# A change to a kernel

A Trainium2 kernel in Tile. Each change is traced through the code before it is run; then its result is given, and at the end why.

## The inputs

From the reference program:

~~~python
kernel_name = 'mk_decoder_preln_d1_seqx_r4_683c66'
~~~

The reference program's inputs, by name, type and shape:

~~~text
x: float32 [32, 128, 256]
ctx_1024: float32 [32, 128, 256]
L0_attn_Wq: float32 [256, 256]
L0_attn_bq: float32 [256]
L0_attn_Wk: float32 [256, 256]
L0_attn_bk: float32 [256]
L0_attn_Wv: float32 [256, 256]
L0_attn_bv: float32 [256]
L0_attn_Wo: float32 [256, 256]
L0_attn_bo: float32 [256]
L0_xattn_Wq: float32 [256, 256]
L0_xattn_Wk: float32 [256, 256]
L0_xattn_Wv: float32 [256, 256]
L0_ffn_w1_w: float32 [1024, 256]
L0_ffn_w1_s: float32 [1024]
L0_ffn_w2_w: float32 [1024, 256]
L0_ffn_w2_s: float32 [1024]
L0_ffn_h1_w: float32 [1024, 1024]
L0_ffn_h1_s: float32 [1024]
L0_ffn_h2_w: float32 [1024, 1024]
L0_ffn_h2_s: float32 [1024]
L0_ffn_w3_w: float32 [256, 1024]
L0_ffn_w3_s: float32 [256]
~~~

## The kernel

This version passes the check below. Lines that stand in the diff are not repeated here, as marked.

~~~python
from contextlib import ExitStack
import concourse.bass as bass
import concourse.tile as tile
from concourse import mybir
from concourse.bass import ts
# ... lines 6 to 11 stand in the diff
AX = mybir.AxisListType
PSUM = bass.MemoryType.PSUM
P = 128
B, S, D = 32, 128, 256
H, HD = 16, 16
HID = 1024
DC = D // P
HC = HID // P
# ... lines 20 to 29 stand in the diff
    + [(4, k, D) for k in range(HC)]
)
QK_SCALE = 0.25
@with_exitstack
def decoder_block_kernel(
    ctx: ExitStack,
    tc: tile.TileContext,
    x: bass.AP,
    ctxT: bass.AP,
    wattn: bass.AP,
    w1T: bass.AP,
    w2T: bass.AP,
    h1T: bass.AP,
    h2T: bass.AP,
    w3T: bass.AP,
    cols: bass.AP,
    rows: bass.AP,
    out: bass.AP,
):
    nc = tc.nc
    const = ctx.enter_context(tc.tile_pool(name="const", bufs=1))
    xpool = ctx.enter_context(tc.tile_pool(name="xpool", bufs=1))
    small = ctx.enter_context(tc.tile_pool(name="small", bufs=4))
    ident = const.tile([P, P], F32, name="ident")
# ... lines 54 to 125 stand in the diff
        nc.sync.dma_start(
            out=stage[:, :width], in_=(w1T, w2T, h1T, h2T, w3T)[which][ts(k, P), :]
        )
        high = dst[:, k, :]
        nc.gpsimd.tensor_copy(high, stage[:, :width])
        nc.vector.scalar_tensor_tensor(
# ... lines 132 to 177 stand in the diff
                rden.unsqueeze(2).to_broadcast([P, H, HD]),
# ... lines 179 to 314 stand in the diff
            high = hid.tile([P, TB], F32R, tag="high", name=f"{name}h", bufs=16)
            low = hid.tile([P, TB], F32R, tag="low", name=f"{name}l", bufs=16)
# ... lines 317 to 322 stand in the diff
                for part in range(2):
                    nc.tensor.matmul(
                        pp,
                        lhsT=w[:, k, ts(c, P)],
                        rhs=parts[part],
                        start=(k == 0 and part == 0),
                        stop=(k == len(src) - 1 and part == 1),
                    )
            return pp
        def gelu_layer(w, src, c_scale):
            res = []
            for c in range(HC):
                t = hid.tile([P, TB], F32, tag="h", name="hg", bufs=3)
                nc.scalar.activation(
                    t, hidden(w, src, c), AF.Gelu, scale=col[:, c_scale + c : c_scale + c + 1]
                )
# ... lines 339 to 346 stand in the diff
                nc.scalar.activation(
                    sil, hidden(W1, xs3, c), AF.Silu, scale=col[:, C_W1 + c : C_W1 + c + 1]
                )
                t = hid.tile([P, TB], F32, tag="h", name="hs", bufs=3)
                nc.vector.scalar_tensor_tensor(
                    t, hidden(W2, xs3, c), col[:, C_W2 + c : C_W2 + c + 1], sil, ALU.mult, ALU.mult
                )
                h.append(split(t, "s"))
            h = gelu_layer(H1, h, C_H1)
            h = gelu_layer(H2, h, C_H2)
            for j in range(NB):
                b = blk * NB + j
                py = ps_f.tile([P, TB], F32, tag="mm", name="py")
                for k in range(HC):
                    for part in range(2):
                        nc.tensor.matmul(
                            py[:, :D],
                            lhsT=h[k][part][:, ts(j, S)],
                            rhs=W3[:, k, :],
                            start=(k == 0 and part == 0),
                            stop=(k == HC - 1 and part == 1),
                        )
                y = hid.tile([P, D], F32, tag="y", name="y", bufs=2)
                nc.vector.tensor_tensor(y, py[:, :D], row[:, 2, :], ALU.mult)
                nc.gpsimd.tensor_tensor(y, y, batch(b), ALU.add)
                nc.sync.dma_start(out=out[b], in_=y)
        count = small.tile([P, 1], F32, tag="count", name="count", bufs=1)
        nc.vector.tensor_reduce(count, flags, AX.X, ALU.add)
        ones = small.tile([P, 1], F32, tag="ones", name="ones", bufs=1)
        nc.gpsimd.memset(ones, 1.0)
        pc = ps_f.tile([P, TB], F32, tag="mm", name="pc")
        nc.tensor.matmul(pc[0:1, 0:1], lhsT=count, rhs=ones, start=True, stop=True)
        inexact = const.tile([1, 1], mybir.dt.int32, name="inexact")
        nc.vector.tensor_scalar(inexact, pc[0:1, 0:1], 0.0, None, ALU.is_gt)
    n_inexact = nc.values_load(
        inexact[0:1, 0:1], min_val=0, max_val=1, skip_runtime_bounds_check_because="it is 0 or 1"
    )
    with tc.If(n_inexact > 0):
        with tc.tile_pool(name="wg", bufs=1) as wg, tc.tile_pool(name="hig", bufs=2) as hig, tc.tile_pool(
            name="ps_g", bufs=8, space=PSUM
        ) as ps_g:
            full = []
            for w in (w1T, w2T, h1T, h2T, w3T):
                t = wg.tile([P, w.shape[0] // P, w.shape[1]], F32, name=f"G{len(full)}")
                nc.sync.dma_start(out=t, in_=w.rearrange("(c p) o -> p c o", p=P))
                full.append(t)
            def product(w, src, c):
                pp = ps_g.tile([P, TB], F32, tag="mm", name="pg")
                for k, t in enumerate(src):
                    nc.tensor.matmul(
                        pp[:, :S], lhsT=w[:, k, ts(c, P)], rhs=t, start=(k == 0), stop=(k == len(src) - 1)
                    )
                return pp[:, :S]
            def layer(make):
                res = []
                for c in range(HC):
                    t = hig.tile([P, S], F32, tag="gh", name="gh", bufs=20)
                    make(t, c)
                    res.append(t)
                return res
# ... lines 407 to 413 stand in the diff
                    pt = ps_g.tile([P, TB], F32, tag="mm", name="gpt")
                    nc.tensor.transpose(pt[:, :S], xn[:, ts(c, P)], ident)
                    t = hig.tile([P, S], F32, tag="xT", name="gxT", bufs=4)
                    nc.scalar.copy(t, pt[:, :S])
                    h.append(t)
                def gated(t, c):
                    sil = hig.tile([P, S], F32, tag="gs", name="gs")
                    nc.scalar.activation(
                        sil, product(full[0], h, c), AF.Silu, scale=col[:, C_W1 + c : C_W1 + c + 1]
                    )
                    nc.vector.scalar_tensor_tensor(
                        t, product(full[1], h, c), col[:, C_W2 + c : C_W2 + c + 1], sil, ALU.mult, ALU.mult
                    )
                h = layer(gated)
                for w, c_scale in ((full[2], C_H1), (full[3], C_H2)):
                    h = layer(
                        lambda t, c: nc.scalar.activation(
                            t, product(w, h, c), AF.Gelu, scale=col[:, c_scale + c : c_scale + c + 1]
                        )
                    )
                py = ps_g.tile([P, TB], F32, tag="mm", name="pgy")
                for k in range(HC):
                    nc.tensor.matmul(
                        py[:, :D], lhsT=h[k], rhs=full[4][:, k, :], start=(k == 0), stop=(k == HC - 1)
                    )
                y = hig.tile([P, D], F32, tag="gy", name="gy")
                nc.vector.tensor_tensor(y, py[:, :D], row[:, 2, :], ALU.mult)
                nc.gpsimd.tensor_tensor(y, y, batch(b), ALU.add)
                nc.sync.dma_start(out=out[b], in_=y)
def kernel(**inputs):
    import numpy as np
    import concourse.bacc as bacc
    from concourse.bass_utils import run_bass_kernel_spmd as run
    a = {k: np.asarray(v) for k, v in inputs.items()}
    def columns(v):
        return v.reshape(-1, P).T
# ... lines 450 to 461 stand in the diff
                )
            ]
        ),
        "w1T": a["L0_ffn_w1_w"].T,
        "w2T": a["L0_ffn_w2_w"].T,
        "h1T": a["L0_ffn_h1_w"].T,
        "h2T": a["L0_ffn_h2_w"].T,
        "w3T": a["L0_ffn_w3_w"].T,
# ... lines 470 to 476 stand in the diff
                )
            ],
            axis=1,
        ),
        "rows": np.stack([a["L0_attn_bv"], a["L0_attn_bo"], a["L0_ffn_w3_s"]]),
    }
    nc = bacc.Bacc("TRN2", target_bir_lowering=False, num_devices=1)
    ins, args = {}, []
    for name, v in arrays.items():
        v = np.ascontiguousarray(v)
        ins[f"in_{name}_dram"] = v
        args.append(
            nc.dram_tensor(f"in_{name}_dram", v.shape, mybir.dt.from_np(v.dtype), kind="ExternalInput").ap()
        )
    args.append(nc.dram_tensor("out_0_dram", (B, S, D), F32, kind="ExternalOutput").ap())
    with tile.TileContext(nc) as tc:
        decoder_block_kernel(tc, *args)
    r = run(nc, [ins], core_ids=[0])
    return r.results[0]["out_0_dram"]
~~~

## The check

Each version is built for the chip and then run in the instruction-level simulator with its race detector on. The run must end, and the outputs must be finite and agree with the reference within bounds. A version can fail by a data race, a semaphore race, a deadlock, NaN or inf, wrong values, a read of memory that it has not written, or a refusal by the build. The simulator fills memory that was never written with NaN and refuses most reads of bytes that still belong to an earlier tile. Tile gives a tile its slot at its first write; tiles of one tag take their slots in the order in which the code first writes them, while other ready work may be reordered; a deadlock over slots is found when the kernel is built. The race detector takes semaphore waits and drains, with what follows from them, as order. Queue order serves between TensorE's matmuls and transposes, except in the row-tile case below; on another engine it does not order a compute instruction's write after an earlier compute instruction's read, whatever the distance. It also counts as data races, when nothing orders them, two engines on one PSUM bank and 32-partition quadrant, reads included; two matmuls from different row tiles of one tiling mode into one bank and quadrant; and two Pool instructions in which different Q7 cores both read or both write the same 16 partitions, the cores being counted from each operand's start partition. A wait on an engine's compute instruction covers its earlier compute instructions. Most reads of SBUF or PSUM bytes last written under another tensor's name are refused, padding included.

## Change 1, to the kernel above

~~~diff
--- before.py
+++ after.py
@@ -6,6 +6,7 @@
 from concourse.masks import make_identity, make_upper_triangular
 from concourse._compat import with_exitstack
 F32 = mybir.dt.float32
+I32 = mybir.dt.int32
 F32R = mybir.dt.float32r
 AF = mybir.ActivationFunctionType
 ALU = mybir.AluOpType
@@ -20,10 +21,13 @@
 NB = 4
 TB = NB * S
 NBLK = B // NB
+NPAIR = B // 2
+SKEW = 3
 G = 4
-VW = HD + 1
+VW = 2 * HD
 LN_EPS = 1e-5
 ATTN_EPS = 1e-6
+RSQRT_SEED = 1597463007.0
 FFN_SLICES = (
     [(m, k, HID) for m in (0, 1) for k in range(DC)]
     + [(m, k, HID) for m in (2, 3) for k in range(HC)]
@@ -54,72 +58,20 @@
     make_identity(nc, ident)
     causal = const.tile([P, P], F32, name="causal")
     make_upper_triangular(nc, causal, val=1.0, diag=True)
-    eps = const.tile([P, 1], F32, name="eps")
-    nc.gpsimd.memset(eps, LN_EPS)
     col = const.tile([P, cols.shape[1]], F32, name="col")
     nc.scalar.dma_start(out=col, in_=cols)
     C_PAR, C_PARS, C_BQ, C_BK, C_W1, C_W2, C_H1, C_H2 = 0, 2, 4, 6, 8, 16, 24, 32
     row = const.tile([P, 3, D], F32, name="row")
     nc.scalar.dma_start(out=row, in_=rows.partition_broadcast(P))
-    xs = [xpool.tile([P, NB, D], F32, tag=f"x{n}", name=f"x{n}") for n in range(NBLK)]
+    xs = [xpool.tile([P, 2, D], F32, tag=f"x{n}", name=f"x{n}") for n in range(NPAIR)]
     def batch(b):
-        return xs[b // NB][:, b % NB, :]
-    def stats(mv, b):
-        st = small.tile([P, 6], F32, tag="st", name="st")
-        nc.vector.bn_stats(out=st, in_=batch(b))
-        nc.vector.bn_aggr(out=mv[:, b, :], in_=st)
-    def inverse_deviation(mv, rstd, b0, b1):
-        nc.scalar.activation(rstd[:, b0:b1], mv[:, b0:b1, 1], AF.Sqrt, bias=eps)
-        nc.vector.reciprocal(rstd[:, b0:b1], rstd[:, b0:b1])
-    def normed(ln, mv, rstd, blk):
-        xns = []
-        for j in range(NB):
-            b = blk * NB + j
-            xn = ln.tile([P, D], F32, tag="xn", name="xn", bufs=4)
-            nc.vector.tensor_scalar(
-                xn, batch(b), mv[:, b, 0:1], rstd[:, b : b + 1], ALU.subtract, ALU.mult
-            )
-            xns.append(xn)
-        return xns
-    def transposed(ps, xns, c):
-        pt = ps.tile([P, TB], F32, tag="mm", name="pt")
-        for j in range(NB):
-            nc.tensor.transpose(pt[:, ts(j, S)], xns[j][:, ts(c, P)], ident)
-        return pt
-    def normed_transposed(ps, ln, mv, rstd, blk):
-        xnT = ln.tile([P, DC, TB], F32, tag="xnT", name="xnT")
-        xns = normed(ln, mv, rstd, blk)
-        for c in range(DC):
-            nc.scalar.copy(xnT[:, c, :], transposed(ps, xns, c))
-        return xnT
-    def project(ps, w, src, c):
-        pp = ps.tile([P, TB], F32, tag="mm", name="pp")
-        for d in range(DC):
-            nc.tensor.matmul(
-                pp, lhsT=w[:, d, ts(c, P)], rhs=src[:, d, :], start=(d == 0), stop=(d == DC - 1)
-            )
-        return pp
-    def token_major(ps, w, src, j):
-        pp = ps.tile([P, TB], F32, tag="mm", name="pv")
-        for d in range(DC):
-            nc.tensor.matmul(
-                pp[:, :D], lhsT=src[:, d, ts(j, S)], rhs=w[:, d, :], start=(d == 0), stop=(d == DC - 1)
-            )
-        return pp[:, :D]
-    def slot(h):
-        c, g, e = h // 8, (h % 8) // 2, h % 2
-        return g, 2 * c + e
-    mv1 = const.tile([P, B, 2], F32, name="mv1")
-    rstd1 = const.tile([P, B], F32, name="rstd1")
-    mv2 = const.tile([P, B, 2], F32, name="mv2")
-    rstd2 = const.tile([P, B], F32, name="rstd2")
-    mv3 = const.tile([P, B, 2], F32, name="mv3")
-    rstd3 = const.tile([P, B], F32, name="rstd3")
-    W1, W2, H1 = (
-        const.tile([P, w.shape[0] // P, w.shape[1]], F32R, name=n)
-        for n, w in (("W1", w1T), ("W2", w2T), ("H1", h1T))
+        return xs[b // 2][:, b % 2, :]
+    W1, W2 = (
+        const.tile([P, w.shape[0] // P, w.shape[1]], F32R, name=n) for n, w in (("W1", w1T), ("W2", w2T))
     )
     flags = const.tile([P, len(FFN_SLICES)], F32, name="flags")
+    nmean3 = const.tile([P, B], F32, name="nmean3")
+    rstd3 = const.tile([P, B], F32, name="rstd3")
     def load_exact(stages, n, dst):
         which, k, width = FFN_SLICES[n]
         stage = stages.tile([P, HID], F32, tag="stage", name="stage")
@@ -132,46 +84,138 @@
             stage[:, :width], stage[:, :width], 1.0, high.bitcast(F32), ALU.mult, ALU.not_equal,
             accum_out=flags[:, n : n + 1],
         )
-    with tc.tile_pool(name="wa", bufs=1) as wa, tc.tile_pool(name="ln", bufs=2) as ln, tc.tile_pool(
-        name="stages", bufs=2
-    ) as stages, tc.tile_pool(
-        name="qk", bufs=2
-    ) as qkp, tc.tile_pool(name="att", bufs=2) as att, tc.tile_pool(
-        name="ps_mm", bufs=4, space=PSUM
-    ) as ps_mm, tc.tile_pool(name="ps_sc", bufs=1, space=PSUM) as ps_sc:
+    def pair_stats(n, nmean, rstd):
+        mv = small.tile([P, 2, 2], F32, tag="mv", name="mv")
+        for j in range(2):
+            st = small.tile([P, 6], F32, tag="st", name="st")
+            nc.vector.bn_stats(out=st, in_=xs[n][:, j, :])
+            nc.vector.bn_aggr(out=mv[:, j, :], in_=st)
+        nc.gpsimd.tensor_scalar(nmean, mv[:, :, 0], -1.0, None, ALU.mult)
+        v = small.tile([P, 2], F32, tag="v", name="v")
+        nc.vector.tensor_scalar(v, mv[:, :, 1], LN_EPS, None, ALU.add)
+        nc.vector.tensor_scalar(rstd.bitcast(I32), v.bitcast(I32), -0.5, RSQRT_SEED, ALU.mult, ALU.add)
+        hv = small.tile([P, 2], F32, tag="hv", name="hv")
+        nc.gpsimd.tensor_scalar(hv, v, -0.5, None, ALU.mult)
+        t = small.tile([P, 2], F32, tag="t", name="t")
+        for _ in range(4):
+            nc.gpsimd.tensor_tensor(t, rstd, rstd, ALU.mult)
+            nc.gpsimd.tensor_tensor(t, t, hv, ALU.mult)
+            nc.gpsimd.tensor_scalar(t, t, 1.5, None, ALU.add)
+            nc.gpsimd.tensor_tensor(rstd, rstd, t, ALU.mult)
+    with ExitStack() as pools, tc.manual_schedule(engines={mybir.EngineType.PE}):
+        pool = lambda name, bufs, **kw: pools.enter_context(tc.tile_pool(name=name, bufs=bufs, **kw))
+        wa, att, stages = pool("wa", 1), pool("att", 2), pool("stages", 2)
+        ps_s = pool("ps_s", 1, space=PSUM)
+        ps_m = pool("ps_m", 4, space=PSUM)
         W = wa.tile([P, 7, DC, D], F32, name="W")
-        nc.sync.dma_start(out=xs[0], in_=x[0:NB].rearrange("b s d -> s b d"))
-        for n in range(7):
-            nc.sync.dma_start(out=W[:, n], in_=wattn[n].rearrange("(c p) o -> p c o", p=P))
-            if n + 1 < NBLK:
-                nc.sync.dma_start(
-                    out=xs[n + 1], in_=x[(n + 1) * NB : (n + 2) * NB].rearrange("b s d -> s b d")
-                )
+        order = (1, 0, 2, 3, 5, 4, 6)
+        loads = iter(range(NPAIR))
+        def load_x(count):
+            for _, n in zip(range(count), loads):
+                nc.sync.dma_start(out=xs[n], in_=x[2 * n : 2 * n + 2].rearrange("b s d -> s b d"))
+        load_x(1)
+        for n in order:
+            nc.scalar.dma_start(out=W[:, n], in_=wattn[n].rearrange("(c p) o -> p c o", p=P))
+            load_x(2)
+        load_x(NPAIR)
         WQ, WK, WV, WO, XQ, XK, XV = (W[:, n] for n in range(7))
-        def values_tile():
-            v = att.tile([P, H, VW], F32, tag="v", name="v", bufs=3)
-            nc.gpsimd.memset(v[:, :, HD:VW], 1.0)
-            return v
-        def weighted_values(weights, v):
-            po = ps_mm.tile([P, TB], F32, tag="mm", name="po")
-            for h in range(H):
-                g, k = slot(h)
+        va, vb = [], []
+        for n in range(2):
+            for vs, name in ((va, "va"), (vb, "vb")):
+                v = wa.tile([P, 2, H, VW], F32, name=f"{name}{n}")
+                nc.gpsimd.memset(v, 1.0)
+                vs.append(v)
+        zs = []
+        for n in range(2):
+            z = wa.tile([P, G, 32], F32, name=f"z{n}")
+            nc.gpsimd.memset(z, 0.0)
+            zs.append(z)
+        sel = wa.tile([P, 4], F32, name="sel")
+        nc.vector.tensor_reduce(
+            sel, ident.rearrange("p (g u i) -> p i g u", g=G, i=4)[:, :, :, 0:2], AX.XY, ALU.add
+        )
+        ones = wa.tile([P, P], F32R, name="ones")
+        nc.vector.tensor_scalar(ones, ident, 0.0, 1.0, ALU.mult, ALU.add)
+        def bank(name):
+            return ps_m.tile([P, 4, S], F32, tag="m", name=name)
+        def scores_banks(name):
+            return [ps_s.tile([P, 2, 4, S], F32, tag=f"s{u}", name=f"{name}{u}") for u in range(2)]
+        def normed_pair(n, nmean, rstd, tag):
+            xns = []
+            for j in range(2):
+                xn = att.tile([P, D], F32, tag=tag, name=tag, bufs=4)
+                nc.gpsimd.tensor_scalar(
+                    xn, xs[n][:, j, :], nmean[:, j : j + 1], rstd[:, j : j + 1], ALU.add, ALU.mult
+                )
+                xns.append(xn)
+            return xns
+        def transposed_pair(xns, tag):
+            pt = bank("pt").rearrange("p a s -> p (a s)").rearrange("p (c j s) -> p c j s", c=DC, j=2)
+            for j in range(2):
+                for c in range(DC):
+                    nc.tensor.transpose(pt[:, c, j, :], xns[j][:, ts(c, P)], ident)
+            xT = att.tile([P, DC, 2 * S], F32, tag=tag, name=tag)
+            nc.scalar.copy(xT.rearrange("p c t -> p (c t)"), pt.rearrange("p c j s -> p (c j s)"))
+            return xT
+        def project(w, src):
+            pp = bank("pp").rearrange("p a s -> p (a s)").rearrange("p (c t) -> p c t", c=DC)
+            for c in range(DC):
+                for d in range(DC):
+                    nc.tensor.matmul(
+                        pp[:, c, :], lhsT=w[:, d, ts(c, P)], rhs=src[:, d, :], start=(d == 0), stop=(d == DC - 1)
+                    )
+            return pp
+        def token_major(pp, w, src):
+            for d in range(DC):
+                nc.tensor.matmul(pp, lhsT=src[:, d, :], rhs=w[:, d, :], start=(d == 0), stop=(d == DC - 1))
+            return pp
+        def values(w, src):
+            pp = bank("pv").rearrange("p a s -> p (a s)").rearrange("p (j o) -> p j o", j=2)
+            for j in range(2):
+                token_major(pp[:, j, :], w, src[:, :, ts(j, S)])
+            return pp.rearrange("p j (h e) -> p j h e", e=HD)
+        def masked(src, c0, tag):
+            two = att.tile([P, DC, 2, 2 * S], F32, tag=tag, name=tag)
+            for par in range(2):
+                nc.gpsimd.tensor_scalar(
+                    two[:, :, par, :], src, col[:, c0 + par : c0 + par + 1], None, ALU.mult
+                )
+            return two
+        def scores(sc, loaded, streamed, j, c, start, stop):
+            for g in range(G):
                 nc.tensor.matmul(
-                    po[:, h * VW : (h + 1) * VW],
-                    lhsT=weights[g][:, k, :],
-                    rhs=v[:, h, :],
-                    start=True,
-                    stop=True,
-                )
-            return po[:, : H * VW].rearrange("p (h w) -> p h w", w=VW)
-        def divided(po, add):
+                    sc[g // 2][:, g % 2, 2 * c : 2 * c + 2, :],
+                    lhsT=loaded[32 * g : 32 * g + 32, c, ts(j, S)],
+                    rhs=streamed[32 * g : 32 * g + 32, c, :, ts(j, S)],
+                    start=start,
+                    stop=stop,
+                )
+        def weighted(weights, v, tag):
+            pf = bank("pf")
+            for i in range(4):
+                for g in range(G):
+                    nc.tensor.matmul(
+                        pf[32 * g : 32 * g + 32, i, :],
+                        lhsT=v[:, 4 * i + g, :],
+                        rhs=weights[g // 2][:, g % 2, i, :],
+                        start=True,
+                        stop=True,
+                    )
+            f = att.tile([P, 4, S], F32, tag=tag, name=tag)
+            nc.scalar.copy(f, pf)
+            return f
+        def divided(f, add, tag):
+            po = bank("po")
+            for i in range(4):
+                nc.tensor.transpose(po[:, i, :], f[:, i, :], ident)
+            po = po.rearrange("p i (g w) -> p (i g) w", w=VW)
             rden = small.tile([P, H], F32, tag="rden", name="rden")
             if add:
                 nc.vector.tensor_scalar(rden, po[:, :, HD], add, None, ALU.add)
                 nc.vector.reciprocal(rden, rden)
             else:
                 nc.vector.reciprocal(rden, po[:, :, HD])
-            o = att.tile([P, D], F32, tag="o", name="o", bufs=3)
+            o = att.tile([P, D], F32, tag=tag, name=tag)
             nc.vector.tensor_tensor(
                 o.rearrange("p (h e) -> p h e", e=HD),
                 po[:, :, 0:HD],
@@ -179,136 +223,197 @@
                 ALU.mult,
             )
             return o
-        for b in range(NB):
-            stats(mv1, b)
-        inverse_deviation(mv1, rstd1, 0, NB)
-        for b in range(NB, B):
-            stats(mv1, b)
-        inverse_deviation(mv1, rstd1, NB, B)
-        def elu_plus_one(pp, bias):
-            e = att.tile([P, TB], F32, tag="e", name="e")
-            nc.scalar.activation(e, pp, AF.Exp, bias=bias)
-            r = att.tile([P, TB], F32, tag="r", name="r")
-            nc.scalar.activation(r, pp, AF.Relu, bias=bias)
-            return e, r
-        def finish_linear(b, weights, v):
-            o = divided(weighted_values(weights, v), ATTN_EPS)
-            pt = ps_mm.tile([P, TB], F32, tag="mm", name="pot")
+        def pair_scalars():
+            return (
+                small.tile([P, 2], F32, tag="nmean", name="nmean"),
+                small.tile([P, 2], F32, tag="rstd", name="rstd"),
+            )
+        A = [dict() for _ in range(NPAIR)]
+        def a_norm(m):
+            scal = pair_scalars()
+            pair_stats(m, *scal)
+            A[m]["xn"] = normed_pair(m, *scal, "xna")
+            for j in range(2):
+                nc.gpsimd.tensor_tensor(xs[m][:, j, :], xs[m][:, j, :], row[:, 1, :], ALU.add)
+        def a_transpose(m):
+            A[m]["xT"] = transposed_pair(A[m].pop("xn"), "xTa")
+        def phi(pp, c0, tag):
+            e = att.tile([P, DC, 2 * S], F32, tag="e", name="e")
+            r = att.tile([P, DC, 2 * S], F32, tag="r", name="r")
+            for c in range(DC):
+                nc.scalar.activation(e[:, c, :], pp[:, c, :], AF.Exp, bias=col[:, c0 + c : c0 + c + 1])
+            for c in range(DC):
+                nc.scalar.activation(r[:, c, :], pp[:, c, :], AF.Relu, bias=col[:, c0 + c : c0 + c + 1])
+            t = att.tile([P, DC, 2 * S], F32, tag=tag, name=tag)
+            nc.vector.scalar_tensor_tensor(t, e, 1.0, r, ALU.min, ALU.add)
+            return t
+        def a_keys(m):
+            A[m]["k"] = phi(project(WK, A[m]["xT"]), C_BK, "ka")
+        def a_queries(m):
+            A[m]["q"] = masked(phi(project(WQ, A[m]["xT"]), C_BQ, "qa"), C_PAR, "qa2")
+        def a_values(m):
+            A[m]["v"] = v = va[m % 2]
+            nc.vector.tensor_tensor(
+                v[:, :, :, 0:HD],
+                values(WV, A[m].pop("xT")),
+                row[:, 0, :].rearrange("p (h e) -> p h e", e=HD).unsqueeze(1).to_broadcast([P, 2, H, HD]),
+                ALU.add,
+            )
+        def a_scores(m, j):
+            sc = scores_banks("sa")
+            for c in range(DC):
+                scores(sc, A[m]["k"], A[m]["q"], j, c, True, True)
+            A[m]["w", j] = weights = []
+            for u in range(2):
+                at = att.tile([P, 2, 4, S], F32, tag=f"at{u}", name="at", bufs=1)
+                nc.vector.tensor_tensor(
+                    at.rearrange("p g i s -> p (g i) s"),
+                    sc[u].rearrange("p g i s -> p (g i) s"),
+                    causal.unsqueeze(1).to_broadcast([P, 8, S]),
+                    ALU.mult,
+                )
+                weights.append(at)
+        def a_weighted(m, j):
+            A[m]["f", j] = weighted(A[m].pop(("w", j)), A[m]["v"][:, j], "fa")
+        def a_divide(m, j):
+            A[m]["o", j] = divided(A[m].pop(("f", j)), ATTN_EPS, "oa")
+        def a_turn(m, j):
+            pt = bank("pot").rearrange("p a s -> p (a s)")[:, : DC * S]
+            o = A[m].pop(("o", j))
             for c in range(DC):
                 nc.tensor.transpose(pt[:, ts(c, P)], o[:, ts(c, P)], ident)
             oT = att.tile([P, DC, S], F32, tag="oT", name="oT")
-            nc.scalar.copy(oT.rearrange("p c s -> p (c s)"), pt[:, : DC * S])
-            nc.gpsimd.tensor_tensor(batch(b), batch(b), row[:, 1, :], ALU.add)
-            nc.vector.tensor_tensor(batch(b), token_major(ps_mm, WO, oT, 0), batch(b), ALU.add)
-            stats(mv2, b)
-        pending = None
-        for blk in range(NBLK):
-            xnT = normed_transposed(ps_mm, ln, mv1, rstd1, blk)
-            kT = qkp.tile([P, DC, TB], F32, tag="a", name="kT")
-            q2 = qkp.tile([P, DC, 2, TB], F32, tag="a2", name="q2")
+            nc.scalar.copy(oT.rearrange("p c s -> p (c s)"), pt)
+            A[m]["oT", j] = oT
+        def a_out(m, j):
+            pp = token_major(bank("pw").rearrange("p a s -> p (a s)")[:, :D], WO, A[m].pop(("oT", j)))
+            nc.vector.tensor_tensor(xs[m][:, j, :], pp, xs[m][:, j, :], ALU.add)
+            if j == 1:
+                scal = pair_scalars()
+                pair_stats(m, *scal)
+                Bs[m]["xn"] = normed_pair(m, *scal, "xnb")
+        Bs = [dict() for _ in range(NPAIR)]
+        def b_load(m):
+            cT = att.tile([P, DC, 2 * S], F32, tag="cT", name="cT")
+            nc.sync.dma_start(out=cT, in_=ctxT[:, ts(m, 2 * S)].rearrange("(c p) t -> p c t", p=P))
+            Bs[m]["c"] = cT
+        def b_transpose(m):
+            Bs[m]["xT"] = transposed_pair(Bs[m].pop("xn"), "xTb")
+        def b_queries(m):
+            pp = project(XQ, Bs[m].pop("xT"))
+            Bs[m]["q"] = q = att.tile([P, DC, 2 * S], F32, tag="qb", name="qb")
+            nc.scalar.copy(q, pp)
+            Bs[m]["q2"] = masked(q, C_PARS, "qb2")
+        def b_keys(m):
+            pp = project(XK, Bs[m]["c"])
+            Bs[m]["k"] = k = att.tile([P, DC, 2 * S], F32, tag="kb", name="kb")
+            nc.scalar.copy(k, pp)
+            Bs[m]["k2"] = masked(k, C_PARS, "kb2")
+        def b_values(m):
+            Bs[m]["v"] = v = vb[m % 2]
+            nc.scalar.copy(v[:, :, :, 0:HD], values(XV, Bs[m].pop("c")))
+        def b_maxima(m, j):
+            sc = scores_banks("sm")
             for c in range(DC):
-                e, r = elu_plus_one(project(ps_mm, WK, xnT, c), col[:, C_BK + c : C_BK + c + 1])
-                nc.vector.scalar_tensor_tensor(kT[:, c, :], e, 1.0, r, ALU.min, ALU.add)
-                e, r = elu_plus_one(project(ps_mm, WQ, xnT, c), col[:, C_BQ + c : C_BQ + c + 1])
-                nc.vector.scalar_tensor_tensor(r, e, 1.0, r, ALU.min, ALU.add)
-                for par in range(2):
-                    nc.vector.tensor_scalar(
-                        q2[:, c, par, :], r, col[:, C_PAR + par : C_PAR + par + 1], None, ALU.mult
-                    )
-            for j in range(NB):
-                b = blk * NB + j
-                v = values_tile()
-                nc.vector.tensor_tensor(
-                    v[:, :, 0:HD],
-                    token_major(ps_mm, WV, xnT, j).rearrange("p (h e) -> p h e", e=HD),
-                    row[:, 0, :].rearrange("p (h e) -> p h e", e=HD),
-                    ALU.add,
-                )
-                weights = []
-                for g in range(G):
-                    sc = ps_sc.tile([P, 4, S], F32, tag=f"sc{g}", name=f"sc{g}")
-                    for c in range(DC):
-                        nc.tensor.matmul(
-                            sc[:, 2 * c : 2 * c + 2, :],
-                            lhsT=kT[32 * g : 32 * g + 32, c, ts(j, S)],
-                            rhs=q2[32 * g : 32 * g + 32, c, :, ts(j, S)],
-                            start=True,
-                            stop=True,
-                        )
-                    at = att.tile([P, 4, S], F32, tag="at", name="at", bufs=8)
-                    nc.vector.tensor_tensor(
-                        at, sc, causal.unsqueeze(1).to_broadcast([P, 4, S]), ALU.mult
-                    )
-                    weights.append(at)
-                if pending is not None:
-                    finish_linear(*pending)
-                pending = (b, weights, v)
-        finish_linear(*pending)
-        inverse_deviation(mv2, rstd2, 0, B)
-        for n, (which, _, _) in enumerate(FFN_SLICES):
-            if which <= 2:
-                load_exact(stages, n, (W1, W2, H1)[which])
-        def finish_softmax(b, weights, v):
-            o = divided(weighted_values(weights, v), None)
-            nc.gpsimd.tensor_tensor(batch(b), batch(b), o, ALU.add)
-            stats(mv3, b)
-        pending = None
-        for blk in range(NBLK):
-            cT = att.tile([P, DC, TB], F32, tag="cT", name="cT")
-            nc.sync.dma_start(out=cT, in_=ctxT[:, ts(blk, TB)].rearrange("(c p) t -> p c t", p=P))
-            k2 = qkp.tile([P, DC, 2, TB], F32, tag="a2", name="k2")
+                scores(sc, Bs[m]["q"], Bs[m]["k2"], j, c, True, True)
+            z = zs[j]
+            nm = small.tile([P, G, 4], F32, tag="nm", name="nm")
+            for u in range(2):
+                nc.vector.tensor_reduce(
+                    nm[:, 2 * u : 2 * u + 2, :], sc[u], AX.X, ALU.max, negate=True
+                )
+            high = z[:, :, 0:4].bitcast(F32R)
+            nc.vector.tensor_copy(high, nm)
+            nc.vector.tensor_tensor(z[:, :, 4:8], nm, z[:, :, 0:4], ALU.subtract)
+        def b_turn_maxima(m, j):
+            pz = bank("pz").rearrange("p a s -> p (a s)")[:, :S]
+            nc.tensor.transpose(pz, zs[j].rearrange("p g r -> p (g r)"), ident)
+            mT = att.tile([P, 4, S], F32R, tag="mT", name="mT")
+            nc.vector.tensor_tensor(
+                mT, pz.unsqueeze(1).to_broadcast([P, 4, S]), sel.unsqueeze(2).to_broadcast([P, 4, S]), ALU.mult
+            )
+            Bs[m]["mT", j] = mT
+        def b_scores(m, j):
+            sc = scores_banks("se")
             for c in range(DC):
-                pk = project(ps_mm, XK, cT, c)
-                for par in range(2):
-                    nc.scalar.activation(
-                        k2[:, c, par, :], pk, AF.Copy, scale=col[:, C_PARS + par : C_PARS + par + 1]
-                    )
-            xnT = normed_transposed(ps_mm, ln, mv2, rstd2, blk)
-            qT = qkp.tile([P, DC, TB], F32, tag="a", name="qT")
-            for c in range(DC):
-                nc.scalar.copy(qT[:, c, :], project(ps_mm, XQ, xnT, c))
-            for j in range(NB):
-                b = blk * NB + j
-                v = values_tile()
-                nc.vector.tensor_copy(
-                    v[:, :, 0:HD], token_major(ps_mm, XV, cT, j).rearrange("p (h e) -> p h e", e=HD)
-                )
-                weights = []
-                for g in range(G):
-                    sc = ps_sc.tile([P, 4, S], F32, tag=f"sc{g}", name=f"sx{g}")
-                    for c in range(DC):
-                        nc.tensor.matmul(
-                            sc[:, 2 * c : 2 * c + 2, :],
-                            lhsT=qT[32 * g : 32 * g + 32, c, ts(j, S)],
-                            rhs=k2[32 * g : 32 * g + 32, c, :, ts(j, S)],
-                            start=True,
-                            stop=True,
-                        )
-                    mx = small.tile([P, 4], F32, tag="mx", name="mx")
-                    nc.vector.tensor_reduce(mx, sc, AX.X, ALU.max)
-                    pr = att.tile([P, 4, S], F32, tag="pr", name="pr", bufs=4)
-                    nc.vector.tensor_tensor(
-                        pr, sc, mx.unsqueeze(2).to_broadcast([P, 4, S]), ALU.subtract
-                    )
-                    nc.scalar.activation(pr, pr, AF.Exp)
-                    pt = ps_mm.tile([P, 4, S], F32, tag="mm", name="ppt")
-                    for k in range(4):
-                        nc.tensor.transpose(pt[:, k, :], pr[:, k, :], ident)
-                    at = att.tile([P, 4, S], F32, tag="at", name="prT", bufs=8)
-                    nc.scalar.copy(at, pt)
-                    weights.append(at)
-                if pending is not None:
-                    finish_softmax(*pending)
-                pending = (b, weights, v)
-        finish_softmax(*pending)
-        inverse_deviation(mv3, rstd3, 0, B)
+                scores(sc, Bs[m]["k"], Bs[m]["q2"], j, c, c == 0, False)
+            mT = Bs[m].pop(("mT", j))
+            for g in range(G):
+                nc.tensor.matmul(
+                    sc[g // 2][:, g % 2],
+                    lhsT=ones[32 * g : 32 * g + 32, :],
+                    rhs=mT[32 * g : 32 * g + 32],
+                    start=False,
+                    stop=True,
+                )
+            Bs[m]["w", j] = weights = []
+            for u in range(2):
+                pr = att.tile([P, 2, 4, S], F32, tag=f"pr{u}", name="pr", bufs=1)
+                nc.scalar.activation(pr, sc[u], AF.Exp)
+                weights.append(pr)
+        def b_weighted(m, j):
+            Bs[m]["f", j] = weighted(Bs[m].pop(("w", j)), Bs[m]["v"][:, j], "fb")
+        def b_divide(m, j):
+            o = divided(Bs[m].pop(("f", j)), None, "ob")
+            nc.gpsimd.tensor_tensor(xs[m][:, j, :], xs[m][:, j, :], o, ALU.add)
+            if j == 1:
+                pair_stats(m, nmean3[:, 2 * m : 2 * m + 2], rstd3[:, 2 * m : 2 * m + 2])
+        def step(m):
+            b = m - SKEW
+            def a(f, m, *args):
+                if 0 <= m < NPAIR:
+                    f(m, *args)
+            a(a_norm, m + 2)
+            a(b_load, b + 2)
+            a(b_maxima, b, 0)
+            a(b_weighted, b - 1, 1)
+            a(a_divide, m - 1, 1)
+            a(b_transpose, b + 1)
+            a(b_keys, b + 1)
+            a(a_scores, m, 0)
+            a(b_turn_maxima, b, 0)
+            a(b_divide, b - 1, 1)
+            a(a_turn, m - 1, 1)
+            a(a_transpose, m + 1)
+            a(b_queries, b + 1)
+            a(b_scores, b, 0)
+            a(a_weighted, m, 0)
+            a(a_out, m - 1, 1)
+            a(a_keys, m + 1)
+            a(b_maxima, b, 1)
+            a(b_weighted, b, 0)
+            a(a_divide, m, 0)
+            a(a_queries, m + 1)
+            a(a_scores, m, 1)
+            a(b_turn_maxima, b, 1)
+            a(b_divide, b, 0)
+            a(a_turn, m, 0)
+            a(b_values, b + 1)
+            a(b_scores, b, 1)
+            a(a_weighted, m, 1)
+            a(a_out, m, 0)
+            a(a_values, m + 1)
+        a_norm(0)
+        a_norm(1)
+        b_load(0)
+        a_transpose(0)
+        a_keys(0)
+        a_queries(0)
+        a_values(0)
+        for m in range(NPAIR + SKEW + 1):
+            step(m)
+            if m == SKEW:
+                for n, (which, _, _) in enumerate(FFN_SLICES):
+                    if which <= 1:
+                        load_exact(stages, n, (W1, W2)[which])
     with tc.tile_pool(name="wf", bufs=1) as wf, ExitStack() as ctx2:
+        H1 = wf.tile([P, HC, HID], F32R, name="H1")
         H2 = wf.tile([P, HC, HID], F32R, name="H2")
         W3 = wf.tile([P, HC, D], F32R, name="W3")
         with tc.tile_pool(name="stages2", bufs=4) as stages:
             for n, (which, _, _) in enumerate(FFN_SLICES):
-                if which > 2:
-                    load_exact(stages, n, (H2, W3)[which - 3])
+                if which > 1:
+                    load_exact(stages, n, (H1, H2, W3)[which - 2])
         hid = ctx2.enter_context(tc.tile_pool(name="hid", bufs=2, reuse_waits="tile"))
         ps_f = ctx2.enter_context(tc.tile_pool(name="ps_f", bufs=8, space=PSUM))
         def split(t, name, engine=nc.gpsimd):
@@ -317,6 +422,11 @@
             (engine.copy if engine is nc.scalar else engine.tensor_copy)(high, t)
             nc.vector.tensor_tensor(low, t, high.bitcast(F32), ALU.subtract)
             return high, low
+        def transposed(xns, c):
+            pt = ps_f.tile([P, TB], F32, tag="mm", name="pt")
+            for j in range(NB):
+                nc.tensor.transpose(pt[:, ts(j, S)], xns[j][:, ts(c, P)], ident)
+            return pt
         def hidden(w, src, c):
             pp = ps_f.tile([P, TB], F32, tag="mm", name="ph")
             for k, parts in enumerate(src):
@@ -339,8 +449,15 @@
                 res.append(split(t, "g"))
             return res
         for blk in range(NBLK):
-            xns = normed(hid, mv3, rstd3, blk)
-            xs3 = [split(transposed(ps_f, xns, c), "x", nc.scalar) for c in range(DC)]
+            xns = []
+            for j in range(NB):
+                b = blk * NB + j
+                xn = hid.tile([P, D], F32, tag="xn", name="xn", bufs=4)
+                nc.vector.tensor_scalar(
+                    xn, batch(b), nmean3[:, b : b + 1], rstd3[:, b : b + 1], ALU.add, ALU.mult
+                )
+                xns.append(xn)
+            xs3 = [split(transposed(xns, c), "x", nc.scalar) for c in range(DC)]
             h = []
             for c in range(HC):
                 sil = hid.tile([P, TB], F32, tag="sil", name="sil", bufs=2)
@@ -407,7 +524,7 @@
             for b in range(B):
                 xn = hig.tile([P, D], F32, tag="xn", name="gxn")
                 nc.vector.tensor_scalar(
-                    xn, batch(b), mv3[:, b, 0:1], rstd3[:, b : b + 1], ALU.subtract, ALU.mult
+                    xn, batch(b), nmean3[:, b : b + 1], rstd3[:, b : b + 1], ALU.add, ALU.mult
                 )
                 h = []
                 for c in range(DC):
@@ -450,12 +567,13 @@
     odd = (np.arange(P) // HD) % 2
     parity = np.stack([1 - odd, odd], axis=1).astype(np.float32)
     scaled_parity = np.where(parity > 0, np.float32(QK_SCALE), np.float32(0))
+    by_group = np.arange(D).reshape(DC, 2, G, HD).transpose(0, 2, 1, 3).reshape(D)
     arrays = {
         "x": a["x"],
         "ctxT": a["ctx_1024"].reshape(B * S, D).T,
         "wattn": np.stack(
             [
-                a[n].T
+                (a[n][by_group] if n[-2:] in ("Wq", "Wk") else a[n]).T
                 for n in (
                     "L0_attn_Wq", "L0_attn_Wk", "L0_attn_Wv", "L0_attn_Wo",
                     "L0_xattn_Wq", "L0_xattn_Wk", "L0_xattn_Wv",
@@ -470,7 +588,7 @@
         "cols": np.concatenate(
             [parity, scaled_parity]
             + [
-                columns(a[n])
+                columns(a[n][by_group] if n[-2:] in ("bq", "bk") else a[n])
                 for n in (
                     "L0_attn_bq", "L0_attn_bk",
                     "L0_ffn_w1_s", "L0_ffn_w2_s", "L0_ffn_h1_s", "L0_ffn_h2_s",
~~~

### Trace

1. The diff in order.
 - Constants: `VW` goes from 17 to 32; `SKEW`, `NPAIR`, `RSQRT_SEED` and `I32` are new.
 - `xs` becomes 16 pair tiles; `H1` leaves `const`; `nmean3` and `rstd3` replace the mv/rstd tiles.
 - `pair_stats` replaces the Sqrt path with Newton steps, mostly on Pool.
 - Both attention phases become one pipeline under `manual_schedule(engines={PE})`. Its pools are `wa`, `att`, `stages`, `ps_s` (tags s0, s1) and `ps_m` (tag m).
 - `H1` is loaded in `wf`; `transposed` uses `ps_f`; the FFN norm becomes add and mult.
 - On the host, rows of Wq, Wk, bq and bk are permuted by `by_group`.

2. PSUM space. `ps_s.tile([P, 2, 4, S])` is 4096 bytes, two banks; two tags with one buffer make 4. `ps_m` has 4 tiles of 2048 bytes. The total is 8, exactly the memory.

3. Do row tiles share a bank? `scores` writes `sc[g // 2][:, g % 2, ...]` with operands from partitions 32g. g = 0,1 take the two banks of s0 and g = 2,3 those of s1. In `b_scores` the `ones[32 * g : 32 * g + 32, :]` matmul goes to the same bank from the same row tile. Each bank of `ps_s` therefore sees one row tile throughout the pipeline. `weighted` has K=128 and writes partitions 32g, which are column tiles in disjoint quadrants; the Trainium skill's page on PSUM allows these in one bank.

4. Accumulation in `b_scores`. For c=0, `start=True` clears the bank and writes columns 0 to 255. For c=1, `start=False` writes 256 to 511, whose bits are clear, so it overwrites. The ones matmul, `start=False` over 512 columns, then adds everywhere. This is the first idiom of the Trainium skill's PSUM page. In `a_scores` and `b_maxima` each c starts anew, but clearing touches bits only, and nothing accumulates.

5. Head order. `by_group` puts at (c, g, par, e) the old index 128c+64par+16g+e, head 8c+4par+g. With i=2c+par that is 4i+g. `weighted` uses `v[:, 4 * i + g, :]`, and `divided` views `po` as `p (i g) w`. All three agree, and the parity mask matches 16-row halves of each 32.

6. Maxima. `z` has 32 columns per group: 0:4 the rounded negative maximum, 4:8 the remainder, the rest zero from memset. Transposed, row 32g+r holds it by query. `sel[p,i]` sums identity columns 32g+4u+i for u=0,1, so it is 1 at r=i and r=4+i. Summing 32 rows with ones gives the negative maximum at [key, i, query]. `b_maxima` has query on the output partition and `b_scores` has key there, so the broadcast is along the right axis. The softmax is indifferent to small rounding in it.

7. Is every byte written first? `va` and `vb` are memset entirely to 1.0 before columns 0:16 are filled; column 16 serves as denominator, with M=32 filling all of `pf`. `load_x` zips the range first, so no tile is skipped: 1 + 14 + 1 = 16. W's seven slots are all loaded.

8. `pair_stats`: the seed is -0.5·bits + 1597463007 in fp32, off by perhaps a hundred units near 1e9, harmless to a seed. t = y²·(-0.5v)+1.5, then y·t, four times: converged. `nmean` is negative and consumers use `ALU.add`, both in the FFN and in the guarded path. The write through `bitcast(I32)` stays in the same tile. Pool reads only SBUF here; `masked` takes `phi`'s result or the copies `q`, `k`, never PSUM.

9. Slots with PE in code order: can a tile be needed later than its slot's next claimant?
 - First trips: `a_norm(0)` and `a_norm(1)` fill the four `xna`; `a_transpose(0)` comes before `a_norm(2)`.
 - Middle step m=8, b=5: `a_keys(9)` takes `ka` of pair 7, last read in step 7. `a_queries(9)` likewise.
 - `at0` and `at1` have one buffer: `a_scores(8,0)`, `a_weighted(8,0)`, `a_scores(8,1)`, `a_weighted(8,1)` alternate.
 - `pr`: `b_weighted(4,1)` opens the step before `b_scores(5,0)`; `b_weighted(5,0)` precedes `b_scores(5,1)`.
 - `kb` of pair 6 replaces pair 4, last read by `b_scores(4,1)` a step earlier.
 - `xnb`: `b_transpose(6)` precedes `a_out(7,1)`, which fills pair 7.
 - `vb[0]` for pair 6 is written after `b_weighted(4,1)`.
 - Last, m=19: b-1=15 runs `b_weighted` and `b_divide`, completing the pairs.

 No claimant precedes its predecessor's last reader.

10. `b_load(0)` runs twice: in the prologue and in step 1, where b+2 = 0. The first `cT` is written and never read; its slot frees after the write, and pair 1 takes it in step 2. This wastes a load only.

11. SBUF in the pipeline, in bytes: const 21056, xpool 32768, small 1472, wa 32288, att 104448, stages 8192, total 200224 of about 208 KiB. The FFN phase is closer: 55296 for const, xpool and small, 73728 for `wf`, 81920 for `hid`, giving 210944. That is under about 208 KiB. The old FFN phase sums the same way to 54752+32768+576+40960+81920 = 210976, so demand falls by 32.

12. Operands. DVE instructions take at most one PSUM input: `mT` has `pz` and `sel`, `at` has `sc` and `causal`. The `a_values` patterns have three free dimensions at most. F32R operands `ones` and `mT` are written as F32R. The Trainium skill does not say whether an F32R matmul at a 32-row tile is restricted beyond position rules, nor describe `negate=True`.

13. Residual order. `a_norm` adds `row[:, 1, :]` after `normed_pair` has read xs; `a_out` adds the projection; stats come at j=1, after j=0 in the previous step. `b_divide` adds the second attention, then stats. FFN loads: `which <= 1` at m = 3, the rest into H1, H2, W3 by `which - 2`, so all 28 flags are written.

14. Weighing. No fault was established. The riskiest new access is the ones matmul adding onto scores in the row-tiled banks, closed by `sc[g // 2][:, g % 2]` with the matching `32 * g` operands. Remaining doubt lies in builder rules for the F32R row tile and for integer `tensor_scalar`. The forecast is a pass.

Verdict before the run: it passes the check (chance of passing: 77 in 100).

### Result

The version passed the check.

## Why change 1 passed

A near version read memory that it had not written, or went out of bounds:

~~~text
RuntimeError: Attempt to read data for sbuf tensor x1_79 (id: 11) accessed memory that's uninitialized
~~~

From that version to this one:

~~~diff
--- before.py
+++ after.py
@@ -112,5 +112,5 @@
         loads = iter(range(NPAIR))
         def load_x(count):
-            for n, _ in zip(loads, range(count)):
+            for _, n in zip(range(count), loads):
                 nc.sync.dma_start(out=xs[n], in_=x[2 * n : 2 * n + 2].rearrange("b s d -> s b d"))
         load_x(1)
~~~

The easiest place to break was the prefetch of `xs`. `loads` is one shared iterator that three kinds of call consume in turn. `zip` asks its arguments from left to right, and in `for _, n in zip(range(count), loads):` the range ends first, so no pair is pulled and thrown away. The counts are 1, then seven times 2, then the 1 pair left: 16, all of `NPAIR`.

The near version wrote `for n, _ in zip(loads, range(count)):`. There `load_x(1)` issues pair 0, pulls 1 from `loads`, finds the range empty and drops it. Each of the first four `load_x(2)` calls likewise drops one more, and the fifth issues 14 and 15 and finds `loads` empty: counted by hand, pairs 1, 4, 7, 10 and 13 are never loaded. The message names `x1_79`, the first of these. The reader is likely `nc.vector.bn_stats(out=st, in_=xs[n][:, j, :])` with n=1, as the message names no instruction. The two versions differ in that one line only.

The deciding rule is in the code, Python's `zip` order; the message shows its effect.

On a chip. No chip run of this version is shown, and a pass in the simulator leaves that open.

The trace in hindsight. Step 7 decided it: "`load_x` zips the range first, so no tile is skipped" names the very line that the near version reverses, and its 1 + 14 + 1 = 16 recounts. The totals of step 11, 200224, 210944 and 210976, recount too. Step 14 ranked the ones matmul as riskiest; the near run failed at the loads instead, though step 3 does close that matmul with the one-row-tile-per-bank argument. The pass settles, for the checker only, the doubts in steps 12 and 14 about the F32R operands at 32-row tiles, `negate=True` and the integer `tensor_scalar`.

To carry over. When a change feeds loads from a shared iterator through `zip` with a bounded range, check which argument is asked first, and list the indices issued by each call until every tile that is later read has been loaded.
